# A change to a kernel

A Trainium2 kernel in raw Bass. Each change is traced through the code before it is run; then its result is given, and at the end why.

## The inputs

The reference program's inputs, by name, type and shape:

~~~text
x: float32 [8, 256, 256]
ctx_1024: float32 [8, 256, 256]
fside_Bx1xSxS2_0: float32 [8, 1, 256, 256]
L0_attn_in_proj_w: float32 [256, 1288]
L0_attn_conv_weight: float32 [768, 1, 4]
L0_attn_conv_bias: float32 [768]
L0_attn_dt_bias: float32 [8]
L0_attn_A_log: float32 [8]
L0_attn_D_param: float32 [8]
L0_attn_norm_weight: float32 [512]
L0_attn_out_proj_w: float32 [512, 256]
L0_xattn_Wq: float32 [1024, 256]
L0_xattn_Wk: float32 [1024, 256]
L0_xattn_Wv: float32 [1024, 256]
L0_xattn_Wo: float32 [256, 1024]
L0_ffn_g1: float32 [256]
L0_ffn_g2: float32 [256]
L0_ffn_wq: float32 [256, 256]
L0_ffn_wk: float32 [256, 64]
L0_ffn_wv: float32 [256, 64]
L0_ffn_wo: float32 [256, 256]
L0_ffn_gate: float32 [256, 4]
L0_ffn_w1: float32 [4, 256, 768]
L0_ffn_w2: float32 [4, 768, 256]
L0_ffn_w3: float32 [4, 256, 768]
~~~

## The kernel

This version passes the check below. Parts that the changes do not touch are left out, as marked.

~~~python
from contextlib import ExitStack
import numpy as np
import concourse.bass as bass
from concourse import mybir
F32 = mybir.dt.float32
I32 = mybir.dt.int32
FR = mybir.dt.float32r
ALU = mybir.AluOpType
ACT = mybir.ActivationFunctionType
AX_X = mybir.AxisListType.X
P = 128
B, S, D = 8, 256, 256
KD = D // P
TOK = B * S
GT = 4
NG = TOK // (P * GT)
GN = GT * P
QT = S // P
DI, NST, NH, HD, TAPS = 512, 128, 8, 64, 4
XT = DI // P
CT = XT + 2
PROJ = 2 * DI + 2 * NST + NH
LN_EPS, SSM_EPS = 1e-5, 1e-5
# ... lines 24 to 27 left out
AH, AKV, AD = 16, 4, 16
REP = AH // AKV
# ... lines 30 to 32 left out
NE, HID = 4, 3 * D
# ... lines 34 to 36 left out
C_ID, C_UPTO, C_AFTER, C_CAUSAL, C_ROW, C_LOW = 0, 128, 256, 384, 640, 644
# ... lines 38 to 62 left out
def semaphores(nc, ctx, stage, names):
    return {n: ctx.enter_context(nc.semaphore(f"{stage}_{n}")) for n in names.split()}
# ... lines 65 to 67 left out
def split_matmul(pe, out, a, b, start, stop):
    (ah, al), (bh, bl) = a, b
    pe.matmul(out, ah, bl, start=start, stop=False)
    pe.matmul(out, al, bh, start=False, stop=False)
    return pe.matmul(out, ah, bh, start=False, stop=stop)
class Chain:
    def __init__(self, eng, sem):
        self.eng, self.sem, self.n = eng, sem, 0
    def then(self, ins):
        self.n += 1
        ins.then_inc(self.sem, 1)
    def sync(self):
        if self.n:
            self.eng.wait_ge(self.sem, self.n)
# ... lines 82 to 84 left out
def moments(dve, ch, src, st, mv):
    ch.link(dve.bn_stats(st, src))
    ch.then(dve.bn_aggr(mv, st))
def inverse_root(dve, ch, out, var, eps, tmp):
    ch.link(dve.tensor_scalar(tmp[2], var, eps, None, ALU.add))
    inverse_root_of(dve, ch, out, tmp)
# ... lines 91 to 100 left out
    ch.link(dve.scalar_tensor_tensor(out=out, in0=q, scalar=-FIRST_TERM, in1=scaled, op0=ALU.add, op1=ALU.mult))
# ... lines 102 to 104 left out
    ch.link(dve.scalar_tensor_tensor(out=q, in0=q, scalar=1.0 / 0.375 ** 2, in1=t, op0=ALU.mult, op1=ALU.mult))
    ch.link(dve.scalar_tensor_tensor(out=p, in0=q, scalar=-10.0 / 3, in1=q, op0=ALU.add, op1=ALU.mult))
    ch.link(dve.scalar_tensor_tensor(out=out, in0=p, scalar=5.0, in1=out, op0=ALU.add, op1=ALU.mult))
# ... lines 108 to 111 left out
def normed(dve, ch, out, x, st, mv, rstd, nt, ready):
# ... lines 113 to 116 left out
    for t in range(GT):
        dve.tensor_scalar(out[:, t, :], x[:, t, :], mv[:, t, 0:1], rstd[:, t:t + 1],
                          ALU.subtract, ALU.mult).then_inc(ready, 1)
def transposes_in(pe, src, ident, banks, tiles, ready, done):
    for t in range(GT):
        pe.wait_ge(ready, t + 1)
        for k in range(tiles):
            ins = pe.transpose(banks[k][:, t * P:(t + 1) * P], src[:, t, k * P:(k + 1) * P], ident)
            if t == GT - 1:
                ins.then_inc(done, 1)
def keep_busy(pe, bank, K, n):
    for _ in range(n):
        pe.matmul(bank[:].rearrange("p (a b) -> p a b", b=P), K["identr"][:],
                  K["identr"][:].unsqueeze(1).to_broadcast([P, GN // P, P]), start=True, stop=True)
def part_high(act, out, psum, scale=None):
    if scale is None:
        return act.activation(out, psum, ACT.Copy)
    return act.activation(out, psum, ACT.Identity, scale=scale)
def part_low(dve, out, psum, high, scale=None):
# ... lines 136 to 144 left out
def load_weights(nc, ctx, I, W, RAWS, K, XN, ps, stored):
    s = semaphores(nc, ctx, "w", "x_in chain identity_rounded const_in win_high win_low small_in wout_scaled "
                                 "alog_exp constants_ready diagonal_set x_normed x_turned x_high x_low "
                                 "mamba_high mamba_low cross_high cross_low win_conv_in win_gate_in")
    for n in LATE:
        s[f"{n}_in"] = ctx.enter_context(nc.semaphore(f"w_{n}_in"))
    CONV, GATE = slice(DI, PROJ), slice(0, DI)
    with ExitStack() as own:
        st, mv, rstd, nt = (own.enter_context(nc.sbuf_tensor(f"w_{n}", shape, F32)) for n, shape in
                            (("st", [P, GT, 6]), ("mv", [P, GT, 2]), ("rstd", [P, GT]), ("nt", [P, 3, GT])))
        xn = own.enter_context(nc.sbuf_tensor("w_xn", [P, GT, D], F32))
        raw = RAWS["win"]
        high, low = W["win"]
        block = own.enter_context(nc.Block())
        @block.sync
        def _(sp):
            sp.dma_start(XN[:], I["x"][0]).then_inc(s["x_in"], 16)
# ... lines 162 to 164 left out
            for n in LATE:
                sp.dma_start(RAWS[n][:], I[n]).then_inc(s[f"{n}_in"], 16)
# ... lines 167 to 173 left out
        def _(act):
# ... lines 175 to 178 left out
            act.activation(high[:, :, CONV], raw[:, :, CONV], ACT.Copy).then_inc(s["win_high"], 1)
            act.wait_ge(s["win_gate_in"], 16)
            act.activation(high[:, :, GATE], raw[:, :, GATE], ACT.Copy).then_inc(s["win_high"], 1)
            act.wait_ge(s["const_in"], 16)
            act.activation(K["identr"][:], K["const"][:, C_ID:C_ID + P], ACT.Copy).then_inc(s["identity_rounded"], 1)
            act.wait_ge(s["small_in"], 144)
            act.activation(K["alog"][:], K["alog"][:], ACT.Exp).then_inc(s["alog_exp"], 1)
            for k in range(KD):
                act.wait_ge(s["x_turned"], k + 1)
                part_high(act, K["uh"][:, k, :], ps[k][:]).then_inc(s["x_high"], 1)
        @block.vector
        def _(dve):
# ... lines 191 to 193 left out
            for i, cols in enumerate((CONV, GATE)):
                dve.wait_ge(s["win_high"], i + 1)
                dve.tensor_tensor(low[:, :, cols], raw[:, :, cols], high[:, :, cols].bitcast(F32),
                                  ALU.subtract).then_inc(s["win_low"], 1)
            for k in range(KD):
                dve.wait_ge(s["x_high"], k + 1)
                part_low(dve, K["ul"][:, k, :], ps[k][:], K["uh"][:, k, :]).then_inc(s["x_low"], 1)
            dve.wait_ge(s["alog_exp"], 1)
            dve.tensor_scalar(K["A"][:], K["alog"][:], -1.0, None, ALU.mult).then_inc(s["constants_ready"], 1)
            dve.tensor_scalar(K["taps"][:], K["taps"][:], 0.5, None, ALU.mult).then_inc(s["constants_ready"], 1)
            dve.tensor_scalar(K["tapb"][:], K["tapb"][:], 0.5, None, ALU.mult).then_inc(s["constants_ready"], 1)
# ... lines 205 to 210 stand in the diff
        for k in range(KD):
            ins = split_matmul(pe, bank[:, t * NE:(t + 1) * NE], [x[:, k, t * P:(t + 1) * P] for x in (hh, hl)],
                               [w[:, k, :] for w in gate], k == 0, k == KD - 1)
    ins.then_inc(ready, 1)
def stage_mamba(nc, ctx, g, I, W, RAWS, K, XN, XG, CX, ps, s, w, last):
# ... lines 216 to 227 stand in the diff
        av = sb("av", [P, 2, NH, P])
        lm = sb("lm", [P, 2, NH, P])
        gm = sb("gm", [P, 2, P])
        g01 = sb("g01", [P, P])
        dec = sb("dec", [P, GT, NH])
# ... lines 233 to 242 stand in the diff
        HH = NH // 2
        SIZE = {n: W[n][0].shape[1] * W[n][0].shape[2] for n in LATE}
# ... lines 245 to 247 left out
        def _(sp):
            sp.dma_start(CX[0][:], I["ctxT"][g]).then_inc(s["next_ctx"], 16)
            sp.dma_start(CX[1][:], I["mask"][g]).then_inc(s["next_mask"], 16)
            sp.wait_ge(s["x_times_dt"], 1)
            clear(sp, last)
            sp.wait_ge(s["next_ctx"], 16)
            sp.wait_ge(s["next_mask"], 16)
        @block.gpsimd
        def _(pool):
# ... lines 257 to 270 left out
                ch.link(pool.tensor_tensor(acc[:], acc[:], z2[:], ALU.mult))
            ch.link(pool.tensor_scalar(acc[:], acc[:], 1.0, 2.0, ALU.add, ALU.mult))
# ... lines 273 to 278 stand in the diff
                for k in range(KD):
                    ins = split_matmul(pe, SM[0:NH, :], [w[:, k, PROJ - NH:PROJ] for w in W["win"]],
                                       (uh[:, k, :], ul[:, k, :]), k == 0, k == KD - 1)
                ins.then_inc(s["dt_projected"], 1)
            def turn_dt():
                pe.wait_ge(s["dt_copied"], 1)
                for t in range(GT):
                    ins = pe.transpose(SM[:, t * NH:(t + 1) * NH], dtf[:, t * P:(t + 1) * P], ident[0:NH, 0:NH])
                ins.then_inc(s["dt_turned"], 1)
# ... lines 288 to 306 left out
            def front(t):
                c = t % QT
                if t == 0:
                    pe.wait_ge(s["conv_done"], CT)
                    keep_busy(pe, SM, K, 9)
                    pe.wait_ge(s["conv_silu"], CT)
                    if g:
                        pe.wait_ge(s["logits_copied"], 1)
                if t >= 2:
                    pe.wait_ge(s["x_times_dt"], t - 1)
                for k in range(XT):
                    ins = pe.transpose(T[t % 2][:, k * P:(k + 1) * P], xs[:, k, t * P:(t + 1) * P], ident)
                ins.then_inc(s["x_turned"], 1)
                if t == 0:
                    pe.wait_ge(s["decay_rates"], 1)
# ... lines 322 to 329 left out
                pe.wait_ge(s["decays_masked"], t + 1)
# ... lines 331 to 338 left out
                pe.sem_inc(s["decay_sums"], 1)
            def mid(t):
# ... lines 341 to 350 left out
                ins.then_inc(s["y_product"], 1)
                if t % QT:
# ... lines 353 to 355 left out
                    pe.matmul(YO[:], g01[:], xdd[:], start=True, stop=True).then_inc(s["state_product"], 1)
            def turn(t):
                pe.wait_ge(s["y_gated"], t + 1)
                pe.wait_ge(s["x_times_dt"], min(t + 3, GT))
# ... lines 360 to 364 left out
            def project(t):
# ... lines 366 to 371 left out
                ins.then_inc(s["out_projected"], 1)
# ... lines 373 to 379 left out
            if g == 0:
                pe.wait_ge(w["mamba_low"], 1)
            project(0)
# ... lines 383 to 388 stand in the diff
            act.activation(dtf, SM[0:NH, :], ACT.Copy).then_inc(s["dt_copied"], 1)
            for n in range(CT + 1):
                if n < CT:
# ... lines 392 to 395 left out
                    act.activation(cv[:, n % 3, :], J[n % 2][:], ACT.Identity, bias=K["tapb"][:, f:f + 1],
                                   scale=K["taps"][:, f, TAPS - 1:TAPS]).then_inc(s["conv_begun"], 1)
                if g and n == CT:
                    act.wait_ge(s["logits_ready"], 1)
                    act.activation(K["logits"][:, (g - 1) * GT:g * GT, :], T[0][:, 0:GT * NE].rearrange("p (t e) -> p t e", e=NE),
                                   ACT.Copy).then_inc(s["logits_copied"], 1)
                if n >= 1:
                    act.wait_ge(s["conv_done"], n)
                    if n == CT:
                        act.wait_ge(s["conv_silu"], CT - 2)
# ... lines 406 to 413 left out
            def high(t):
                act.wait_ge(s["y_turned"], t + 1)
                part_high(act, yh[:, t].rearrange("p k n -> p (k n)"), T[t % 2][:]).then_inc(s["y_high"], 1)
            def squares(t):
                act.wait_ge(s["y_gated"], t + 1)
                if t:
                    act.wait_ge(s["y_squares"], t)
                act.activation(sq, y[:, t % 2, :], ACT.Square, accum_out=ss[:, t:t + 1]).then_inc(s["y_squares"], 1)
            def masks(t):
                act.wait_ge(s["decay_rates"], 1)
                if t >= 2:
                    act.wait_ge(s["decay_sums"], t - 1)
                for h in range(NH):
                    ins = act.activation(av[:, t % 2, h, :], upto, ACT.Copy, scale=a[:, t, h:h + 1])
                ins.then_inc(s["decays_masked"], 1)
            def split_high(i):
                n, k = SPLIT[i]
                act.wait_ge(*((w["wout_scaled"], 1) if n == "wout" else (w[f"{n}_in"], 16)))
                act.activation(piece_of(W[n][0], n, k, SIZE[n]), piece_of(RAWS[n], n, k, SIZE[n]),
                               ACT.Copy).then_inc(w["mamba_high"], 1)
            masks(0)
            masks(1)
            for t in range(GT):
                if t >= 2:
                    act.wait_ge(s["y_product"], t - 1)
                for j, bank in enumerate(DB):
                    act.wait_ge(s["decay_sums_half"], 2 * t + j + 1)
                    act.activation(lm[:, t % 2, j * HH:(j + 1) * HH, :], bank[:], ACT.Exp).then_inc(s["decays_exp"], 1)
# ... lines 442 to 445 left out
                for i in range(2 * t, min(2 * t + 2, len(SPLIT))):
                    split_high(i)
# ... lines 448 to 456 stand in the diff
            def convolve(n):
                f = ORDER[n]
                dve.wait_ge(s["conv_begun"], n + 1)
                out = cv[:, n % 3, :].rearrange("p (b l) -> p b l", b=2)
                src = J[n % 2][:].rearrange("p (b l) -> p b l", b=2)
# ... lines 462 to 475 left out
            def split_low(i):
                n, k = SPLIT[i]
                dve.wait_ge(w["mamba_high"], i + 1)
                dve.tensor_tensor(piece_of(W[n][1], n, k, SIZE[n]), piece_of(RAWS[n], n, k, SIZE[n]),
                                  piece_of(W[n][0], n, k, SIZE[n]).bitcast(F32), ALU.subtract).then_inc(w["mamba_low"], 1)
            convolve(0)
            dve.wait_ge(s["dt_turned"], 1)
# ... lines 483 to 505 left out
            def front(t):
# ... lines 507 to 513 left out
                dve.tensor_copy(dec[:, t, :], SM[:, 2 * P:2 * P + NH]).then_inc(s["small_bank_read"], 1)
                if t >= 2:
                    dve.wait_ge(s["y_product"], t - 1)
                dve.tensor_tensor(heads(xd[:, t % 2, :]), heads(T[t % 2][:]), wide(dt[:, t, :]), ALU.mult).then_inc(s["x_times_dt"], 1)
            def decays(t):
# ... lines 519 to 521 left out
                if t % QT:
                    dve.wait_ge(s["chunk_decays_exp"], t)
                    dve.wait_ge(s["x_times_dt"], t)
# ... lines 525 to 528 left out
            def mid(t):
                dve.wait_ge(s["y_product"], t + 1)
# ... lines 531 to 533 left out
                if t % QT:
                    dve.wait_ge(s["state_product"], t // QT + 1)
                    dve.wait_ge(s["chunk_decays_exp"], t + 1)
                    dve.tensor_tensor(heads(yo), heads(YO[:]), wide(dec[:, t, :]), ALU.mult).then_inc(s["state_part"], 1)
# ... lines 538 to 540 left out
                else:
                    dve.tensor_tensor(y[:, t % 2, :], zg[:, t, :], J[t % 2][:], ALU.mult).then_inc(s["y_gated"], 1)
            def low(t):
# ... lines 544 to 546 left out
            for i in range(GT + 1):
                if i < GT:
                    if i == 0:
# ... lines 550 to 555 left out
                        dve.wait_ge(last["stored"], 32)
                        dve.wait_ge(s["decay_rates"], 1)
                    dve.wait_ge(s["x_turned"], i + 1)
# ... lines 559 to 564 left out
                if i >= 2:
                    low(i - 2)
            dve.wait_ge(s["y_squares"], GT)
            inverse_root(dve, ch, rs[:], ss[:], 4 * DI * SSM_EPS, (nt[:, 0], nt[:, 1], nt[:, 2]))
            low(GT - 1)
            for t in range(GT):
                dve.wait_ge(s["out_projected"], t + 1)
                dve.scalar_tensor_tensor(out=XG[:, t, :], in0=OUT[t][:, 0:D], scalar=rs[:, t:t + 1],
                                         in1=XN[:, t, :], op0=ALU.mult, op1=ALU.add).then_inc(s["residual_added"], 1)
# ... lines 574 to 595 stand in the diff
        ot = sb("ot", [P, GT, XI])
        PJ, S3, T2, O2 = ps[0], ps[1:4], ps[4:6], ps[6:8]
        ident = K["const"][:, C_ID:C_ID + P]
        NU = ET * 2
        NHD = 2 * NU
        NV = GT * 2
        EARLY = (NHD - 6, NHD - 4, NHD - 2, NHD)
        TB = (PJ, PJ, PJ, PJ, T2[0], T2[1], PJ, T2[0])
        RB = (*S3, O2[0])
        SIZE = {n: W[n][0].shape[1] * W[n][0].shape[2] for n in LATE}
# ... lines 606 to 647 left out
        def _(pool):
            pool.memset(va[:, :, :, XD], 1.0).then_inc(s["ones_set"], 1)
            for i, (n, k) in enumerate(SPLIT):
                pool.wait_ge(w["cross_high"], i + 1)
                pool.tensor_tensor(piece_of(W[n][1], n, k, SIZE[n]), piece_of(RAWS[n], n, k, SIZE[n]),
                                   piece_of(W[n][0], n, k, SIZE[n]).bitcast(F32), ALU.subtract).then_inc(w["cross_low"], 1)
# ... lines 654 to 667 stand in the diff
                        pe.wait_ge(s["k_low"], j + 1)
                    elif j >= 3:
                        pe.wait_ge(s["q_low"], j)
                w, x = (W["wq"], (uh, ul)) if which == 0 else (W["wk"], c)
                for k in range(KD):
                    ins = split_matmul(pe, bank_of(j, which)[:], [a[:, k, j * P:(j + 1) * P] for a in w],
# ... lines 674 to 702 left out
            def values(n):
# ... lines 704 to 708 left out
                for qt in range(QT):
                    for kt in range(QT):
                        at = (hp * QT + qt) * VW
                        ins = pe.matmul(O2[u % 2][:, at:at + VW], pt[:, n % 2, kt * S + qt * P:kt * S + (qt + 1) * P],
                                        va[:, b * QT + kt, 2 * j + hp, :], start=kt == 0, stop=kt == QT - 1)
                ins.then_inc(s["values_ready"], 1)
            def turn_heads(i):
                t, h = i % GT, i // GT
                if TB[i] in TB[:i]:
                    pe.wait_ge(s["heads_low"], i - TB[:i][::-1].index(TB[i]))
                for m in range(4):
# ... lines 720 to 730 stand in the diff
            project(0, 0)
            project(0, 1)
            project_v(6)
            project_v(7)
# ... lines 735 to 742 stand in the diff
            for n in range(NHD + 1):
                if n + 2 < NHD:
# ... lines 745 to 757 left out
            def project_out(i):
# ... lines 759 to 764 left out
                ins.then_inc(s["out_projected"], 1)
# ... lines 766 to 778 left out
            project_out(5)
            project_out(6)
# ... lines 781 to 790 stand in the diff
                act.wait_ge(s["qk_projected"], projected(j, which))
                if which == 0:
                    if j >= 2:
                        act.wait_ge(s["scores_ready"], 4 * (j - 1))
                    for hp, r in enumerate(own_rows):
                        ins = act.activation(qst[r, j % 2, hp, :], bank_of(j, which)[r, :], ACT.Copy)
                    ins.then_inc(s["q_high"], 1)
                else:
# ... lines 799 to 801 left out
                    act.activation(kh[:], bank_of(j, which)[:], ACT.Copy).then_inc(s["k_high"], 1)
            def high(i):
                act.wait_ge(s["heads_turned"], i + 1)
                if i >= GT:
# ... lines 806 to 815 stand in the diff
            place_v(6)
            place(1, 0)
            place(1, 1)
            for n in range(NHD):
                for qt in range(QT):
                    act.wait_ge(s["scores_masked"], 2 * n + qt + 1)
                    act.activation(pp[:, n % 3, qt, :], pp[:, n % 3, qt, :], ACT.Exp, bias=nm[:, n % 4, qt:qt + 1],
                                   scale=-1.0).then_inc(s["probs_exp"], 1)
                if n % 2:
# ... lines 825 to 827 left out
                    act.activation(pt[:, 0, :], T2[0][:], ACT.Copy).then_inc(s["probs_placed_by_scalar"], 1)
                if next_projection(n - 1):
                    place(*next_projection(n - 1))
                if n % 4 == 3 and n // 4 < len(SPLIT):
# ... lines 832 to 834 left out
                    act.activation(piece_of(W[name][0], name, k, SIZE[name]), piece_of(RAWS[name], name, k, SIZE[name]),
                                   ACT.Copy).then_inc(w["cross_high"], 1)
                if n - 1 in EARLY:
                    high(EARLY.index(n - 1))
            for i in range(EARLY.index(NHD), 2 * GT):
                high(i)
# ... lines 841 to 855 stand in the diff
                b = n // 2 % 2
                dve.wait_ge(s["scores_ready"], n + 1)
                if n >= 3:
                    dve.wait_ge(s["probs_turned"], n - 2)
                for qt in range(QT):
                    dve.tensor_tensor_reduce(out=pp[:, n % 3, qt, :], in0=S3[n % 3][:, qt * S:(qt + 1) * S],
                                             in1=mask[:, b * QT + qt, :], scale=-1.0, scalar=3e38, op0=ALU.add,
                                             op1=ALU.min, accum_out=nm[:, n % 4, qt:qt + 1]).then_inc(s["scores_masked"], 1)
            def place(n):
# ... lines 865 to 867 left out
                dve.tensor_copy(pt[:, n % 2, :], T2[n % 2][:]).then_inc(s["probs_placed_by_vector"], 1)
# ... lines 869 to 879 left out
            def low(i):
                dve.wait_ge(s["heads_high"], i + 1)
                part_low(dve, heads(1, i % GT), TB[i][:].rearrange("p (k n) -> p k n", k=4),
                         heads(0, i % GT)).then_inc(s["heads_low"], 1)
            def place_low(j, which):
                if which == 0:
                    dve.wait_ge(s["q_high"], j + 1)
                    if j:
                        dve.wait_ge(MQ[(j - 1) % 2], 32 * ((j - 1) // 2 + 1))
                    for hp, r in enumerate(own_rows):
                        ins = part_low(dve, ql[r, :], bank_of(j, which)[r, :], qst[r, j % 2, hp, :])
                    ins.then_inc(s["q_low"], 1)
                else:
                    dve.wait_ge(s["k_high"], j + 1)
# ... lines 894 to 901 stand in the diff
            place_v(5)
            place_low(0, 0)
            place_low(0, 1)
            place_v(7)
# ... lines 906 to 918 left out
            def add(t):
                dve.wait_ge(s["out_projected"], GT + t + 1)
                dve.tensor_tensor(XG[:, t, :], XG[:, t, :], RB[t][:, 0:D], ALU.add).then_inc(s["residual_added"], 1)
                dve.wait_ge(s["residual_added"], t + 1)
                moments(dve, ch, XG[:, t, :], st[:, t, :], mv[:, t, :])
            low(4)
            low(5)
            low(6)
            low(7)
# ... lines 928 to 930 left out
def stage_attention(nc, ctx, g, I, W, K, XN, XG, RAW, rows_of, ps, s, weights_in, last):
    weights, at_rows, at_out = rows_of
# ... lines 933 to 938 stand in the diff
        oh, ol = (x.rearrange("p (k n) -> p k n", k=KD) for x in (parts[:, 0:KD * GN], parts[:, KD * GN:2 * KD * GN]))
        K["h"] = oh, ol
        st, mvn, rstn = sb("st", [P, GT, 6]), sb("mvn", [P, GT, 2]), sb("rstn", [P, GT])
        nt, nt2, roots = sb("nt", [P, 3, GT]), sb("nt2", [P, 3, 2, GT]), sb("roots", [P, 2, GT])
        rstd, scale = roots[:, 0], roots[:, 1]
        mv = K["moments"]
        ln = sb("ln", [P, GT, D])
        sq, ss, rs = sb("sq", [P, D]), sb("ss", [P, GT]), sb("rs", [P, GT])
        uh, ul = K["uh"], K["ul"]
        NR, HALF = AH + AKV, AD // 2
        ra, rb = sb("ra", [P, 2, NR * AD]), sb("rb", [P, 2, NR * AD])
# ... lines 950 to 956 stand in the diff
        repeat = sb("repeat", [P, 2 * AKV, 2 * REP, AD], FR)
        NB = 3
        pp = sb("pp", [P, 4, NB * P])
# ... lines 960 to 963 left out
        ident, identr = K["const"][:, C_ID:C_ID + P], K["identr"][:]
        causal = K["const"][:, C_CAUSAL:C_CAUSAL + QT * P]
        BB, SB, TB, OB = ps[0], ps[1:4], ps[4:6], ps[6:8]
# ... lines 967 to 981 left out
        def half(t, hf):
# ... lines 983 to 988 left out
        def _(sp):
            sp.dma_start(XN[:], I["x"][(g + 1) % NG]).then_inc(s["next_x_in"], 16)
# ... lines 991 to 999 left out
            sp.dma_start(at_out[g], XG[:]).then_inc(s["stored"], 16)
# ... lines 1001 to 1003 left out
        def _(pool):
            pool.memset(v[:, :, :, AD], 1.0).then_inc(s["ones_set"], 1)
            pool.tensor_copy(repeat[:], identr.bitcast(F32).rearrange("p (a d) -> p a d", d=AD).unsqueeze(2)
                             .to_broadcast([P, 2 * AKV, 2 * REP, AD])).then_inc(s["repeat_set"], 1)
            for t in range(GT):
# ... lines 1009 to 1011 left out
                pool.tensor_tensor(ks[:, t, :, 1, :], k, ks[:, t, :, 0, :].bitcast(F32), ALU.subtract).then_inc(s["qk_low"], 1)
                pool.tensor_tensor(qs[:, t, :, 1, :], q, qs[:, t, :, 0, :].bitcast(F32), ALU.subtract).then_inc(s["qk_low"], 1)
# ... lines 1014 to 1026 left out
        def _(pe):
# ... lines 1028 to 1068 left out
            def scores(n):
                m, b, r = where(n)
                if m == 0:
                    if r < FIRST:
                        pe.wait_ge(s["first_masked"], FIRST * b + r + 1)
                    else:
                        pe.wait_ge(s["q_masked"], (REP - FIRST) * b + r + 1 - FIRST)
                    if r == 0:
                        pe.wait_ge(s["first_kv_placed"], b + 1)
                else:
                    if n % PER == 0:
                        pe.wait_ge(s["built_placed"], 3 * m)
                    if n % PER < REP:
                        pe.wait_ge(s["q_masked"], REP * m + r + 1)
# ... lines 1083 to 1127 left out
            for n in range(NHD + 1):
# ... lines 1129 to 1146 left out
                if n == NHD - 2:
                    pe.wait_ge(s["heads_normalised"], (NHD - REP) // 2)
                    turn_half(0, ot, BB, s["heads_turned"])
            def project(t):
# ... lines 1151 to 1154 left out
                ins.then_inc(s["out_projected"], 1)
# ... lines 1156 to 1170 left out
        def _(act):
# ... lines 1172 to 1241 left out
            def squares(t):
                act.wait_ge(s["h_ready"], t + 1)
                if t:
                    act.wait_ge(s["h_squares"], t)
                act.activation(sq[:], ln[:, t, :], ACT.Square, accum_out=ss[:, t:t + 1]).then_inc(s["h_squares"], 1)
# ... lines 1247 to 1257 left out
        def _(dve):
# ... lines 1259 to 1362 left out
            def low(hf):
# ... lines 1364 to 1382 left out
def stage_experts(nc, ctx, I, K, W, RAW, normed_rows, out, at_stage, ps, s, stored):
    with ExitStack() as own:
        def sb(name, shape, dt=F32):
            return own.enter_context(nc.sbuf_tensor("e_" + name, shape, dt))
# ... lines 1387 to 1414 left out
        ident = K["const"][:, C_ID:C_ID + P]
        upto, after = K["const"][:, C_UPTO:C_UPTO + P], K["const"][:, C_AFTER:C_AFTER + P]
# ... lines 1417 to 1458 left out
        def _(pe):
# ... lines 1460 to 1484 left out
            def turn_hidden(n):
# ... lines 1486 to 1489 left out
                for m in range(HT):
                    bank, c = (HT0, m * P) if m < 4 else (HT1, (m - 4) * P)
# ... lines 1492 to 1509 left out
            for n in range(SLOTS + 1):
                if n < SLOTS:
                    e = expert[n % 2] = pe.value_load(which[0:1, n:n + 1], min_val=0, max_val=NE - 1)
                    pe.wait_ge(s["x_low"], KD * (n + 1))
# ... lines 1514 to 1527 left out
        def _(act):
            act.wait_ge(s["logits_ready"], 1)
            act.activation(lg[:, NT - GT:NT, :], LG[:, 0:GT * NE].rearrange("p (t e) -> p t e", e=NE),
                           ACT.Copy).then_inc(s["logits_copied"], 1)
# ... lines 1532 to 1535 left out
            for i in range(len(PIECES)):
                act.activation(piece(wh, i), piece(RAW, i), ACT.Copy).then_inc(s["weights_high"], 1)
                if i == 5:
                    act.wait_ge(s["chosen"], 2)
                    act.activation(ch_[:], comb[:], ACT.Copy).then_inc(s["weights_rounded"], 1)
            def x_high(n):
                act.wait_ge(s["x_turned"], n + 1)
                for k in range(KD):
                    part_high(act, xh[:, n % 2, k], XB[:, k * P:(k + 1) * P], K["g2"][:, k:k + 1]).then_inc(s["x_high"], 1)
            x_high(0)
            for n in range(SLOTS + 1):
# ... lines 1547 to 1549 left out
                if n:
# ... lines 1551 to 1553 left out
                    act.activation(hh[:, (n - 1) % 2, 0:4].rearrange("p a b -> p (a b)"), HT0[:], ACT.Copy).then_inc(s["hidden_high"], 1)
                    act.wait_ge(s["hidden_turned"], 2 * n)
                    act.activation(hh[:, (n - 1) % 2, 4:HT].rearrange("p a b -> p (a b)"), HT1[:, 0:END],
                                   ACT.Copy).then_inc(s["hidden_high"], 1)
# ... lines 1558 to 1563 left out
        def _(dve):
            ch = Chain(dve, s["chain"])
            def low_piece(j):
                i = BY_VECTOR[j]
                dve.wait_ge(s["weights_high"], i + 1)
                dve.tensor_tensor(piece(wl, i), piece(RAW, i), piece(wh, i).bitcast(F32),
                                  ALU.subtract).then_inc(s["weights_low_by_vector"], 1)
# ... lines 1571 to 1575 left out
            dve.tensor_tensor(ex[:], lg[:], mx[:].unsqueeze(2).to_broadcast([P, NT, NE]), ALU.subtract).then_inc(s["logits_shifted"], 1)
# ... lines 1577 to 1649 left out
            def x_low(n):
                dve.wait_ge(s["x_high"], KD * (n + 1))
                for k in range(KD):
                    part_low(dve, xl[:, n % 2, k], XB[:, k * P:(k + 1) * P], xh[:, n % 2, k],
                             K["g2"][:, k:k + 1]).then_inc(s["x_low"], 1)
# ... lines 1655 to 1658 left out
            def gated(n, bank, cols, silu_, done):
                dve.wait_ge(silu_, n + 1)
                dve.tensor_tensor(p3[:, n % 2, cols], th[:, n % 2, cols], bank, ALU.mult).then_inc(done, 1)
# ... lines 1662 to 1666 left out
            def scale_rows(n):
# ... lines 1668 to 1670 left out
                dve.tensor_scalar(ys[:, n % 2, :], DN[n % 2][:, 0:D], ws[:, n:n + 1], None, ALU.mult).then_inc(s["rows_scaled"], 1)
            x_low(0)
            for n in range(SLOTS + 1):
# ... lines 1674 to 1680 left out
                if n + 1 < SLOTS:
                    x_low(n + 1)
                if n < SLOTS:
                    dve.wait_ge(s["up_mid"], n + 1)
                    gated(n, UC[:], slice(0, MID), s["first_silu"], s["first_ready"])
# ... lines 1686 to 1692 stand in the diff
         "exp_dt z_tanh y_high y_squares chunk_decays_exp logits_ready logits_copied den_inverted rates_chain chain")
# ... lines 1694 to 1700 stand in the diff
         "probs_exp probs_placed_by_scalar probs_placed_by_vector probs_turned heads_normalised values_ready "
         "k_turned k_copied next_normed next_low next_turned heads_turned heads_low out_projected h_normed "
         "h_turned y_high qk_rotated next_high heads_high h_ready h_squares h_high chain layer_norm_ready")
SEM_E = ("tables_in logits_ready logits_copied logits_shifted gate_exp chain chosen counted weights_rounded "
         "positions_ready lists_ready slots_ready weights_high weights_low_by_pool weights_low_by_vector "
         "gathered_0 gathered_1 gathered_2 x_turned x_high x_low up_first up_last up_mid first_tanh last_tanh "
         "first_silu last_silu last_ready first_ready hidden_turned hidden_high hidden_low down_ready rows_scaled scattered")
def decoder_layer(nc, I, out):
    with ExitStack() as ctx:
        def sb(name, shape, dt=F32):
            return ctx.enter_context(nc.sbuf_tensor(name, shape, dt))
        ps = [ctx.enter_context(nc.psum_tensor(f"bank{i}", [P, 512], F32)) for i in range(8)]
        K = {"const": sb("const", [P, C_N]), "g2": sb("g2", [P, KD]), "logits": sb("logits", [P, NT, NE])}
# ... lines 1714 to 1718 left out
        sC = semaphores(nc, ctx, "c", SEM_C)
        weights_in = ctx.enter_context(nc.semaphore("e_weights_in"))
        with ExitStack() as attn:
            sA = semaphores(nc, attn, "a", SEM_A)
            sB = semaphores(nc, attn, "b", SEM_B)
            def sb(name, shape, dt=F32):
                return attn.enter_context(nc.sbuf_tensor(name, shape, dt))
            at_weights = nc.sbuf_base
            W = {"gate": gate}
            RAWS = {"gate": nc.alloc_sbuf_tensor_at("raw_gate", [P, KD, NE], F32, offset=at_gate_low)}
            for n, shape in (("win", [P, KD, PROJ]), ("wout", [P, XT, D]), ("wq", [P, KD, XI]), ("wk", [P, KD, XI]),
# ... lines 1730 to 1732 left out
                high = sb(n + "_high", shape, FR)
# ... lines 1734 to 1738 left out
            K["moments"], K["dd"] = sb("moments", [P, GT, 2]), sb("dd", [P, XT, P])
            K["uh"], K["ul"] = sb("uh", [P, KD, GN], FR), sb("ul", [P, KD, GN], FR)
            K["identr"] = sb("identr", [P, P], FR)
# ... lines 1742 to 1744 left out
            XN, XG = sb("XN", [P, GT, D]), sb("XG", [P, GT, D])
            at_context = nc.sbuf_base
            CX = sb("context", [P, KD, GN]), sb("mask", [P, GT, S])
            assert at_x % 32 == at_context % 32 == 0
# ... lines 1749 to 1758 stand in the diff
        stage_experts(nc, ctx, I, K, W, RAW, normed_rows, out, at_stage, ps, sE, sC["stored"])
def kernel(x, ctx_1024, fside_Bx1xSxS2_0, L0_attn_in_proj_w, L0_attn_conv_weight, L0_attn_conv_bias, L0_attn_dt_bias,
           L0_attn_A_log, L0_attn_D_param, L0_attn_norm_weight, L0_attn_out_proj_w, L0_xattn_Wq, L0_xattn_Wk,
# ... lines 1762 to 1791 left out
    I = {n: nc.dram_tensor(f"in_{n}", a.shape, F32, kind="ExternalInput").ap()
                           for n, a in ((n, arrays[f"in_{n}"]) for n in laid)}
# ... lines 1794 to 1797 left out
~~~

## The check

Each version is built for the chip and then run in the instruction-level simulator with its race detector on. The run must end, and the outputs must be finite and agree with the reference within bounds. A version can fail by a data race, a semaphore race, a deadlock, NaN or inf, wrong values, a read of memory that it has not written, or a refusal by the build. The simulator fills memory that was never written with NaN and refuses most reads of bytes that still belong to an earlier tile.

## Change 1, to the kernel above

~~~diff
--- before.py
+++ after.py
@@ -205,6 +205,12 @@
             dve.tensor_scalar(K["nw"][:], K["nw"][:], float(DI) ** 0.5, None, ALU.mult).then_inc(s["constants_ready"], 1)
             ch.sync()
     return s
+def project_values(pe, bank, n, context, W):
+    t, half = n // 2, n % 2
+    for k in range(KD):
+        ins = split_matmul(pe, bank[:], [x[:, k, t * P:(t + 1) * P] for x in context],
+                           [w[:, k, half * 512:(half + 1) * 512] for w in W["wv"]], k == 0, k == KD - 1)
+    return ins
 def gate_logits(pe, bank, K, W, ready):
     (hh, hl), gate = K["h"], W["gate"]
     for t in range(GT):
@@ -216,12 +222,13 @@
     with ExitStack() as own:
         def sb(name, shape, dt=F32):
             return own.enter_context(nc.sbuf_tensor(f"a_{name}{g}", shape, dt))
+        xs = sb("xs", [P, CT, GN])
+        context_high, context_low = K["context"]
         yh, yl = sb("yh", [P, GT, XT, P], FR), sb("yl", [P, GT, XT, P], FR)
         y = sb("y", [P, 2, DI])
         st, nt = sb("st", [P, GT, 6]), sb("nt", [P, 3, GT])
         uh, ul = K["uh"], K["ul"]
         cv, th = sb("cv", [P, 3, GN]), sb("th", [P, 2, GN])
-        xs = sb("xs", [P, CT, GN])
         zg = sb("zg", [P, GT, DI])
         dtf = th[0:NH, 1, :]
         v, r, e, den, zz, z2, acc, dt, a = (sb(n, [P, GT, NH]) for n in "v r e den zz z2 acc dt a".split())
@@ -233,10 +240,10 @@
         xd = sb("xd", [P, 2, DI])
         xdd = sb("xdd", [P, DI])
         yo, sq = cv[:, 0, :], th[:, 0, :]
-        ss, rs = sb("ss", [P, GT]), sb("rs", [P, GT])
+        ss, rs, rstd = sb("ss", [P, GT]), sb("rs", [P, GT]), sb("rstd", [P, GT])
         T, J, DB, YO, SM = ps[0:2], ps[2:4], ps[4:6], ps[6], ps[7]
         ZB = (YO, DB[1], T[1], DB[0])
-        OUT = (*DB, SM, J[0])
+        OUT = (*DB, SM, YO)
         ident = K["const"][:, C_ID:C_ID + P]
         upto, after = K["const"][:, C_UPTO:C_UPTO + P], K["const"][:, C_AFTER:C_AFTER + P]
         ORDER = [XT, XT + 1, *range(XT)]
@@ -273,6 +280,9 @@
             ch.link(pool.tensor_tensor(acc[:], acc[:], zz[:], ALU.mult))
             ch.link(pool.tensor_tensor(dt[:], acc[:], r[:], ALU.add))
             pool.tensor_tensor(a[:], dt[:], K["A"][:].unsqueeze(1).to_broadcast([P, GT, NH]), ALU.mult).then_inc(s["decay_rates"], 1)
+            pool.wait_ge(s["context_high"], 1)
+            pool.tensor_tensor(context_low[:], CX[0][:].rearrange("p k n -> p (k n)"), context_high[:].bitcast(F32),
+                               ALU.subtract).then_inc(s["context_low"], 1)
         @block.tensor
         def _(pe):
             def dt_projection():
@@ -383,6 +393,13 @@
             turn(GT - 1)
             for t in range(1, GT):
                 project(t)
+            pe.wait_ge(s["context_low"], 1)
+            if g == 0:
+                pe.wait_ge(w["mamba_low"], 3)
+            for n in range(4):
+                ins = project_values(pe, (*T, *J)[n], n, [x[:].rearrange("p (k n) -> p k n", k=KD) for x in K["context"]], W)
+            ins.then_inc(s["v_projected"], 1)
+            pe.wait_ge(s["v_projected"], 1)
         @block.scalar
         def _(act):
             act.wait_ge(s["dt_projected"], 1)
@@ -448,9 +465,13 @@
                 if t >= 2:
                     squares(t - 2)
                     high(t - 2)
-            for t in (GT - 2, GT - 1):
-                squares(t)
-                high(t)
+            squares(GT - 2)
+            high(GT - 2)
+            act.wait_ge(s["next_ctx"], 16)
+            act.wait_ge(s["y_product"], GT)
+            act.activation(context_high[:], CX[0][:].rearrange("p k n -> p (k n)"), ACT.Copy).then_inc(s["context_high"], 1)
+            squares(GT - 1)
+            high(GT - 1)
         @block.vector
         def _(dve):
             ch = Chain(dve, s["chain"])
@@ -574,22 +595,27 @@
                 dve.wait_ge(s["residual_added"], t + 1)
                 moments(dve, ch, XG[:, t, :], st[:, t, :], K["moments"][:, t, :])
             ch.sync()
-def stage_cross(nc, ctx, g, W, RAWS, K, XG, CX, KL, ps, s, w, last):
+            mv = K["moments"]
+            inverse_root(dve, ch, rstd[:], mv[:, :, 1], LN_EPS, (nt[:, 0], nt[:, 1], nt[:, 2]))
+            for t in range(GT):
+                ch.then(dve.tensor_scalar(XN[:, t, :], XG[:, t, :], mv[:, t, 0:1], rstd[:, t:t + 1], ALU.subtract, ALU.mult))
+            ch.sync()
+def stage_cross(nc, ctx, g, W, RAWS, K, XN, XG, CX, KL, ps, s, w, last):
     with ExitStack() as own:
         def sb(name, shape, dt=F32):
             return own.enter_context(nc.sbuf_tensor(f"b_{name}{g}", shape, dt))
-        st, rstd, nt = sb("st", [P, GT, 6]), sb("rstd", [P, GT]), sb("nt", [P, 3, GT])
+        sb("context_room", [P, 2, KD * GN])
+        eh, el = K["context"]
+        st = sb("st", [P, GT, 6])
         mv = K["moments"]
         uh, ul = K["uh"], K["ul"]
-        cr, mask = CX
-        eh, el = sb("eh", [P, KD * GN], FR), sb("el", [P, KD * GN], FR)
+        mask = CX[1]
         c = [e[:].rearrange("p (k n) -> p k n", k=KD) for e in (eh, el)]
         qst, kst = sb("qst", [P, 2, 2, GN], FR), sb("kst", [P, 2, 2, GN], FR)
         ql, kh, kl = sb("ql", [P, GN], FR), sb("kh", [P, GN], FR), sb("kl", [P, 2, GN], FR)
         klst = KL
         va = sb("va", [P, GT, XH, VW])
         pp = sb("pp", [P, 3, QT, S])
-        xn = pp[:].rearrange("p a q k -> p (a q k)")[:, 0:GT * D].rearrange("p (t d) -> p t d", t=GT)
         nm = sb("nm", [P, 4, QT])
         pt = sb("pt", [P, 2, 2 * S])
         rc = sb("rc", [P, 2, QT, 2])
@@ -654,14 +680,9 @@
         @block.tensor
         def _(pe):
             def project_v(n):
-                t, half = n // 2, n % 2
                 bank = (PJ, *S3)[n % 4]
-                if n >= 4:
-                    pe.wait_ge((s["v_placed_by_scalar"], s["v_placed_by_vector"])[n % 2], n // 2 - 1)
-                for k in range(KD):
-                    ins = split_matmul(pe, bank[:], [x[:, k, t * P:(t + 1) * P] for x in c],
-                                       [w[:, k, half * 512:(half + 1) * 512] for w in W["wv"]], k == 0, k == KD - 1)
-                ins.then_inc(s["v_projected"], 1)
+                pe.wait_ge(s["v_placed_by_scalar"], n - 3)
+                project_values(pe, bank, n, c, W).then_inc(s["v_projected"], 1)
             def project(j, which):
                 if j >= 2:
                     if which == 0:
@@ -720,11 +741,10 @@
                     k = 4 * h + m
                     ins = pe.transpose(TB[i][:, m * P:(m + 1) * P], ot[:, t, k * P:(k + 1) * P], ident)
                 ins.then_inc(s["heads_turned"], 1)
-            keep_busy(pe, O2[0], K, 9)
-            pe.wait_ge(s["context_low"], 1)
-            for n in range(4):
-                project_v(n)
-            transposes_in(pe, xn, ident, T2, KD, s["x_normed"], s["x_turned"])
+            for t in range(GT):
+                for k in range(KD):
+                    ins = pe.transpose(T2[k][:, t * P:(t + 1) * P], XN[:, t, k * P:(k + 1) * P], ident)
+            ins.then_inc(s["x_turned"], 1)
             project_v(4)
             project_v(5)
             pe.wait_ge(s["x_low"], KD)
@@ -735,8 +755,8 @@
             project(1, 0)
             project(1, 1)
             pe.wait_ge(s["ones_set"], 1)
-            pe.wait_ge(s["v_placed_by_scalar"], NV // 2)
-            pe.wait_ge(s["v_placed_by_vector"], NV // 2)
+            pe.wait_ge(s["v_placed_by_scalar"], NV - 2)
+            pe.wait_ge(s["v_placed_by_vector"], 2)
             project(2, 1)
             scores(0)
             scores(1)
@@ -781,10 +801,10 @@
             project_out(7)
         @block.scalar
         def _(act):
-            act.activation(eh[:].rearrange("p (k n) -> p k n", k=KD), cr[:], ACT.Copy).then_inc(s["context_high"], 1)
             def place_v(n):
                 t, half, bank = n // 2, n % 2, (PJ, *S3)[n % 4]
-                act.wait_ge(s["v_projected"], n + 1)
+                if n >= 4:
+                    act.wait_ge(s["v_projected"], n - 3)
                 act.activation(va[:, t, half * 8:half * 8 + 8, 0:XD], bank[:].rearrange("p (h d) -> p h d", h=8),
                                ACT.Copy).then_inc(s["v_placed_by_scalar"], 1)
             def place(j, which):
@@ -806,10 +826,12 @@
                     act.wait_ge(s["out_projected"], i - GT + 1)
                 act.activation(heads(0, i % GT), TB[i][:].rearrange("p (k n) -> p k n", k=4), ACT.Copy).then_inc(s["heads_high"], 1)
             place_v(0)
+            act.wait_ge(s["x_turned"], 1)
+            for k in range(KD):
+                part_high(act, uh[:, k, :], T2[k][:]).then_inc(s["x_high"], 1)
+            place_v(1)
             place_v(2)
-            for k in range(KD):
-                act.wait_ge(s["x_turned"], k + 1)
-                part_high(act, uh[:, k, :], T2[k][:]).then_inc(s["x_high"], 1)
+            place_v(3)
             place_v(4)
             place(0, 0)
             place(0, 1)
@@ -841,15 +863,9 @@
         @block.vector
         def _(dve):
             ch = Chain(dve, s["chain"])
-            dve.wait_ge(s["context_high"], 1)
-            dve.tensor_tensor(c[1], cr[:], c[0].bitcast(F32), ALU.subtract).then_inc(s["context_low"], 1)
-            inverse_root(dve, ch, rstd[:], mv[:, :, 1], LN_EPS, (nt[:, 0], nt[:, 1], nt[:, 2]))
-            for t in range(GT):
-                dve.tensor_scalar(xn[:, t, :], XG[:, t, :], mv[:, t, 0:1], rstd[:, t:t + 1],
-                                  ALU.subtract, ALU.mult).then_inc(s["x_normed"], 1)
             def place_v(n):
                 t, half, bank = n // 2, n % 2, (PJ, *S3)[n % 4]
-                dve.wait_ge(s["v_projected"], n + 1)
+                dve.wait_ge(s["v_projected"], n - 3)
                 dve.tensor_copy(va[:, t, half * 8:half * 8 + 8, 0:XD],
                                 bank[:].rearrange("p (h d) -> p h d", h=8)).then_inc(s["v_placed_by_vector"], 1)
             def masked(n):
@@ -894,8 +910,6 @@
                     if j >= 2:
                         dve.wait_ge(ML[j % 2], 64 * (j // 2))
                     part_low(dve, kl[:, j % 2, :], bank_of(j, which)[:], kh[:]).then_inc(s["k_low"], 1)
-            place_v(1)
-            place_v(3)
             for k in range(KD):
                 dve.wait_ge(s["x_high"], k + 1)
                 part_low(dve, ul[:, k, :], T2[k][:], uh[:, k, :]).then_inc(s["x_low"], 1)
@@ -933,6 +947,8 @@
     with ExitStack() as own:
         def sb(name, shape, dt=F32):
             return own.enter_context(nc.sbuf_tensor(f"c_{name}{g}", shape, dt))
+        if g < NG - 1:
+            qv = sb("qv", [P, 2, REP, GN], FR)
         parts = sb("parts", [P, 2 * KD * GN], FR)
         xr = sb("xr", [P, GT, D])
         qs = parts[:].rearrange("p (t g c d) -> p t g c d", t=GT, g=AKV, c=2)
@@ -950,7 +966,8 @@
         rot = sb("rot", [P, 2, NR * AD])
         ks = sb("ks", [P, GT, AKV, 2, AD], FR)
         v = sb("v", [P, GT, AKV, AVW])
-        qv = sb("qv", [P, 2, REP, GN], FR)
+        if g == NG - 1:
+            qv = sb("qv", [P, 2, REP, GN], FR)
         kv = sb("kv", [P, 2, 2, GN], FR)
         qb = rot[:].rearrange("p a b -> p (a b)")[:, 0:GN]
         kT = sb("kT", [P, GN], FR)
@@ -1686,7 +1703,7 @@
                 if n:
                     scale_rows(n - 1)
             ch.sync()
-SEM_A = ("next_ctx next_mask x_times_dt decay_rates decay_sums decays_masked dt_projected dt_copied dt_turned "
+SEM_A = ("context_high context_low v_projected next_ctx next_mask x_times_dt decay_rates decay_sums decays_masked dt_projected dt_copied dt_turned "
          "conv_done conv_projected z_projected conv_silu x_turned small_bank_read chunk_scores "
          "decays_exp z_gated decay_sums_half scores_decayed y_product x_decayed state_part "
          "state_product y_gated y_low y_turned residual_added out_projected conv_begun conv_tanh minus_abs_dt "
@@ -1694,7 +1711,7 @@
 SEM_B = ("probs_placed_by_scalar probs_placed_by_vector q_moved_even q_moved_odd k_moved_even k_moved_odd "
          "k_low_moved_even k_low_moved_odd q_low k_high ones_set v_placed_by_scalar v_placed_by_vector v_projected k_low qk_projected "
          "scores_masked scores_ready probs_exp probs_turned heads_normalised values_ready heads_low "
-         "heads_turned context_low x_normed x_turned x_low out_projected context_high q_high heads_high "
+         "heads_turned x_turned x_low out_projected q_high heads_high "
          "x_high chain residual_added")
 SEM_C = ("first_q_built first_q_placed first_kv_built first_kv_placed first_masked v_copied next_x_in residual_added stored h_low ones_set repeat_set qk_high qk_low built_placed scores_ready "
          "q_masked y_normed y_turned y_low qkv_projected built_ready scores_masked "
@@ -1749,10 +1766,12 @@
             KL = [nc.alloc_sbuf_tensor_at(f"k_low_twice{i}", [P, 2, GN], FR, offset=at)
                   for i, at in enumerate((at_context, at_x))]
             at_stage = nc.sbuf_base
+            K["context"] = [nc.alloc_sbuf_tensor_at(f"context_{n}", [P, KD * GN], FR, offset=at_stage + i * 4 * KD * GN)
+                            for i, n in enumerate(("high", "low"))]
             w = load_weights(nc, ctx, I, W, RAWS, K, XN, ps, sC["stored"])
             for g in range(NG):
                 stage_mamba(nc, ctx, g, I, W, RAWS, K, XN, XG, CX, ps, sA, w, sC)
-                stage_cross(nc, ctx, g, W, RAWS, K, XG, CX, KL, ps, sB, w, sA)
+                stage_cross(nc, ctx, g, W, RAWS, K, XN, XG, CX, KL, ps, sB, w, sA)
                 stage_attention(nc, ctx, g, I, W, K, XN, XG, RAW, (I, at_rows, at_out), ps, sC, weights_in, sB)
         assert nc.sbuf_base == at_weights
         sE = {"weights_in": weights_in, **semaphores(nc, ctx, "e", SEM_E)}
~~~

### Trace

1. Hunks in order.
- `project_values`: new helper, one [128 x 512] value tile from `context` and `W["wv"]`.
- Mamba allocations: `xs` moves to the front; `rstd` added; `OUT[3]` moves from `J[0]` (bank 2) to `YO` (bank 6).
- Mamba pool: writes `context_low`. PE: four value tiles into banks 0 to 3. ACT: `context_high` before `squares(3)`. DVE: normalises `XG` into `XN`.
- Cross: `context_room` replaces `eh`/`el`; `cr`, `xn`, `rstd`, `nt` go. Counts of `v_projected`, `v_placed_*` and `x_turned` change; `place_v` 1 and 3 go to ACT.
- Attention: `qv` allocated first when `g < NG - 1`.
- Semaphore lists: three names enter A, three leave B. Driver: `K["context"]` at `at_stage`; `XN` passed on.

2. Addresses. `context_high` is at `at_stage`, 4*2*512 = 4096 bytes; `context_low` is the next 4096. In mamba `xs` is the first allocation, 6*512*4 = 12288 bytes, so the pair lies over `xs[:, 0:4]`, the four channel tiles. `at_stage` is `at_context`, asserted a multiple of 32, plus 4096 for `context` and 4096 for `mask`, so it is aligned. In cross, `context_room` takes exactly 8192 bytes first, so no cross buffer lands on the pair. Growth is one [P, 4] in mamba; cross shrinks.

3. Does ACT overwrite `xs` while it is still read? `xs[:, k]` for k < 4 feeds `pe.transpose(T[t % 2]...)` in `front(t)`. ACT waits `act.wait_ge(s["y_product"], GT)`, the fourth `mid`. All fronts stand before it on PE, and the Trainium skill's TensorE page says that matmuls start and complete in program order. Reads of the B and C tiles are in `xs[:, 4]` and `xs[:, 5]`, bytes 8192 to 12287, outside the pair. The left-out lines of `mid` are not seen here; any reads in them ahead of its `y_product` increment are covered by the same wait. The pool write follows ACT through `context_high`, so it inherits that order. The context load is covered by `act.wait_ge(s["next_ctx"], 16)`, and pool gets it through ACT.

4. Can ACT block the fourth `y_product`? Before that wait ACT has finished the loop for t = 0..3 and `squares(2)`, `high(2)`. `squares(3)` and `high(3)` need `y_gated` 4, which DVE gives after `y_product` 4, so nothing before `mid(3)` can need them. PE then waits `context_low` only after `project(3)`; pool reaches it after `context_high`. No cycle appears.

5. Operands. Pool reads and writes SBUF only, with an fp32 source and a float32r output like the existing `cross_low` instructions. ACT Copy is SBUF to SBUF. Each value matmul writes 512 fp32, one bank.

6. PSUM in mamba. `project(3)` writes bank 6. Its last reader is DVE's `state_part` in `mid(3)`, ahead of `y_gated` 4, which `turn(3)` waits for. `y_gated` is built from that result. Banks 2 and 3 are read by DVE up to `y_gated` 4. Banks 0 and 1 hold turned y; their readers are ACT `high` and DVE `low`. The waits of `project` are left out, but `project(3)` multiplies `yh`/`yl` of tile 3, so its inputs postdate those reads. The residual reads are of banks 4, 5, 7 and 6, while PE writes values into 0 to 3, so there is no bank conflict.

7. Are the `wv` parts ready for g = 0? PE waits `w["mamba_low"]` 3. `SPLIT` is left out. One piece sufficed for `wout` (4*256 = 1024 elements); `wv` is 2*1024 = 2048, two pieces of that size, which agrees with 3 if `wv` comes next. The printed lines do not settle the order.

8. `XN` at mamba's end. `moments` is followed by `ch.sync()`; `inverse_root` uses `ch.link`; the new writes use `ch.then` and a final `ch.sync()`. The residual reads of `XN` were completed through `residual_added` waits. `nt` is the [P, 3, GT] scratch already used on this engine. In cross, PE turns `XN` with no wait, relying on the stage boundary after that sync.

9. `KL[1]` sits at `at_x`, apparently the bytes of `XN`. Could the odd k-low move overwrite `XN` before the transposes? It follows DVE `k_low`, which on DVE comes after `x_high` KD, ACT's wait for `x_turned` 1, and the last transpose. Ordered. `KL[0]` over `CX[0]` is safe too, since the context is now read only in mamba.

10. Cross counts. PE `project_v(4..7)` waits `v_placed_by_scalar` 1, 2, 3, 4, and ACT places 0, 1, 2, 3 first, in that order. `v_projected` then reaches 1..4; `place_v(4)` waits 1, DVE `place_v(5)` waits 2, `place_v(6)` waits 3, `place_v(7)` waits 4. Totals: ACT 0, 1, 2, 3, 4, 6 = 6 = NV - 2; DVE 5, 7 = 2. Both final PE waits match. ACT reads banks 0 to 3 unwaited for n < 4, yet PE ended mamba with `pe.wait_ge(s["v_projected"], 1)` on the last matmul, and earlier ones complete before it. `(*T, *J)` is banks 0 to 3, the same as `(PJ, *S3)`.

11. `x_turned` rises once, on the last transpose; ACT waits 1 for both k. `uh` and `ul` follow `x_high` and `x_low`. PE does `project_v(5)` before `x_low`; it needs two scalar placements, and the second comes after `x_high`, which needs only the transposes. No cycle.

12. What survives from attention into the next mamba? `K["h"]`, which is `parts`, is read by the logits there, and a store counted by `stored` is awaited only at DVE's first front. With `qv` first (2*4*512*4 = 16384 bytes), `parts` is 16384..24575 and `xr` 24576..28671. In mamba `xs` is 0..12287, `yh` 12288..20479, `yl` 20480..28671. So both lie exactly under `yh`/`yl`, written only after `y_turned`, far behind the logits and the `stored` wait. Early-written `xs` meets only `qv`. For the last group the old order stands, so the experts stage sees `parts` where it was.

13. Is the second stored source `xr`? Those lines are left out. If it were `ln`, it would lie near 29000..33100, over `y` (28672..32767) and then `st`, `nt` and the first bytes of `cv`, which ACT writes early. The printed lines do not show `ln` being stored; this stays a residual risk.

14. Semaphores. The new A names are all waited inside mamba: `context_high` by pool, `context_low` and `v_projected` by PE. A is passed to cross as `last`, cleared as before. The total is unchanged, plus three and minus three. No printed line still uses B's `x_normed`, `context_high` or `context_low`.

15. Weighing. No printed access breaks. The riskiest is the ACT write of `context_high` over `xs`, closed by `act.wait_ge(s["y_product"], GT)`; next are the order of `SPLIT` and the stored row buffer, both unseen. The forecast is a pass, with a data race as the likeliest alternative.

Verdict before the run: it passes the check (chance of passing: 80 in 100).

### Result

The version passed the check. It also gave the right result on a Trainium2 chip.

## Why change 1 passed

A near version failed with a data race:

~~~text
RaceCondition: Single-core race (core 0)
WRITE(a_xs1) without proper synchronization with prior op READ(c_xr0) that updates c_stored to 32, but this WRITE only waited on c_stored >= 0 since its last clear or decrement (32 increments before that are not counted). The prior op is SDMA packets on HWDGE queue of SP (qSPDynamicHW) engines 0,1,2,3,4,5,6,7,8,9,10,11,12,13,14,15 (#95 on engine 0).
[cut]
~~~

From that version to this one:

~~~diff
--- before.py
+++ after.py
@@ -948,4 +948,6 @@
         def sb(name, shape, dt=F32):
             return own.enter_context(nc.sbuf_tensor(f"c_{name}{g}", shape, dt))
+        if g < NG - 1:
+            qv = sb("qv", [P, 2, REP, GN], FR)
         parts = sb("parts", [P, 2 * KD * GN], FR)
         xr = sb("xr", [P, GT, D])
@@ -965,5 +967,6 @@
         ks = sb("ks", [P, GT, AKV, 2, AD], FR)
         v = sb("v", [P, GT, AKV, AVW])
-        qv = sb("qv", [P, 2, REP, GN], FR)
+        if g == NG - 1:
+            qv = sb("qv", [P, 2, REP, GN], FR)
         kv = sb("kv", [P, 2, 2, GN], FR)
         qb = rot[:].rearrange("p a b -> p (a b)")[:, 0:GN]
~~~

The risk lies where attention for one group meets mamba for the next. `xs` is now mamba's first allocation, 12288 bytes, and it is written early, while the only printed wait for attention's stores is `dve.wait_ge(last["stored"], 32)` at DVE's first front, after the convolutions.

In the near version attention began with `parts` (8192 bytes) and then `xr` (4096). So `xr` lay at 8192..12287, under `xs[:, 4:6]`. `ORDER` begins with `XT` and `XT + 1`, so these are the first channel tiles to be written. The message names this pair: a write of `a_xs1` against the SP queue's read of `c_xr0`, with `c_stored` waited only to 0.

Here `if g < NG - 1:` puts `qv` (16384 bytes) first. `parts` moves to 16384..24575 and `xr` to 24576..28671. `xs` then meets only `qv`. `xr` lies inside `yl` (20480..28671), which `low`, its body left out, appears to write, and the `low` calls stand behind the `stored` wait on DVE.

The rule comes from the message and the code: bytes that a DMA still reads may be rewritten by a compute engine only once that DMA is known complete, here by a wait for its full count. The Trainium skill's DMA page says only the full increment shows completion.

The trace in hindsight. Step 12 decided it: it placed `parts` and `xr` under `yh`/`yl` and left `xs` over `qv` alone. The message settles step 13's doubt: the buffer read by the DMA that takes `c_stored` to 32 is `xr`, not `ln`. Step 15 ranked the `context_high` write as riskiest; the near run shows the `xs` layout was the tighter point.

Steps 3 and 6 leaned on left-out lines of `mid` and `project`, step 7 on `SPLIT`, and step 9 on `at_x` ("apparently the bytes of `XN`"). The pass, on the simulator and on the chip, is consistent with all four but shows none of those lines.

To carry over. When an allocation moves to the front of a stage, add up the byte ranges of the previous stage's buffers that an outstanding store still reads, and check that the first writer over them stands behind the wait for that store's full count.
